# A change to a kernel

A Trainium2 kernel in raw Bass for eight cores. Each change is traced through the code before it is run; then its result is given, and at the end why.

## The inputs

From the reference program:

~~~python
kernel_name = 'mk_prb_d1_jaxref_r4_0fa56d'
~~~

The reference program's inputs, by name, type and shape, before any split over the cores:

~~~text
L0_attn_hidden_states: float32 [1, 2048, 512]
L0_attn_Wq: float32 [512, 512]
L0_attn_Wk: float32 [512, 512]
L0_attn_Wv: float32 [512, 512]
L0_attn_Wo: float32 [512, 512]
L0_attn_Wg1: float32 [16, 512]
L0_attn_Wg2: float32 [512, 16]
L0_attn_o_norm_weight: float32 [16]
L0_ffn_A: float32 [8, 64, 512]
L0_ffn_B: float32 [8, 512, 64]
L0_ffn_Wr: float32 [8, 512]
L0_ffn_br: float32 [8]
~~~

## The kernel

This version passes the check below. Parts that the changes do not touch are left out, as marked.

~~~python
from contextlib import ExitStack
import numpy as np
import concourse.bass as bass
from concourse import mybir
CORES = 8
P = 128
S = 2048
D = 512
NH = 32
HD = 16
HH = HD // 2
CH = 64
NCH = S // CH
# ... lines 14 to 16 left out
KT = D // P
ST = S // P
BW = 512
NB = S // BW
NQ = S // CORES
QT = NQ // P
VW = HD + 1
NPART = 3
SLOTS = 6
KR = SLOTS * HD
PART_ROWS = ((0, 3 * HD), (3 * HD, 5 * HD), (5 * HD, 6 * HD))
RING = 4
HB = 4
NHB = NH // HB
# ... lines 31 to 41 stand in the diff
AX = mybir.AxisListType
Q_AT = {"C": 0, "D": CH, "B": 2 * CH, "A": 3 * CH}
KEYS = {"A": (192, 512), "B": (128, 1024), "C": (64, 1536), "D": (0, 2048)}
RUN0 = [("B", i) for i in range(2)] + [("C", i) for i in range(3)]
RUN1 = [("A", 0)] + [("D", i) for i in range(4)]
NP_ = len(RUN0)
assert all(KEYS[q][1] == BW * sum(1 for r in RUN0 + RUN1 if r[0] == q) for q in "ABCD")
# ... lines 49 to 58 left out
GROUPS = [[[1, 2], [3, 4]], [[5, 0, 9], [6, 7, 10]], [[8, 11, 12, 13], [14, 15]]]
NG = len(GROUPS)
# ... lines 61 to 77 left out
TURN_BANK = 6
# ... lines 79 to 92 left out
def unit_width(u):
    return BW if UNITS[u][0] else NQ
# ... lines 95 to 97 left out
def merge_after(h):
    if h in (NH - HB, NH):
        return h // HB - 1
    if HB < h < NH - HB and h % HB == 2:
        return h // HB - 1
    return None
assert [merge_after(_h) for _h in range(NH + 1) if merge_after(_h) is not None] == list(range(NHB))
def gates_at(h):
    bt = (h + 7) // HB
    return bt if (h + 7) % HB == 0 and 2 <= bt < NHB else None
S1_USES = []
for _h in range(NH):
    for _n in range(NP_):
        if _n == 2 and _h >= 2 and gates_at(_h - 2) is not None:
            S1_USES.append(("gates", gates_at(_h - 2)))
        S1_USES.append((_h, _n))
def s1_at(h, n):
    return S1_USES.index((h, n))
MISC_USES = [("low rank", 0), ("km turned", 0), ("km ordered", 0), ("logits", 0), ("km turned", 1), ("km ordered", 1), ("gates", 0), ("gates", 1), ("masks", 0),
             ("max", 0)]
for _h in range(NH + 1):
    if 1 <= _h + 1 < NH:
        MISC_USES.append(("max", _h + 1))
    if merge_after(_h) is not None:
# ... lines 122 to 124 left out
def masks_at(h):
    return misc_at("masks", 0) if h < HB else misc_at("max", h - 2)
def rows_of(h):
    return (h, h + 2) if h and HB <= h + 2 < NH else (h,)
def build(nc, x, xt, xq, wqkv, wlr, wg2, wo, wa, wb, onorm, br, rope, ropeq, krows, cbias, fut, perm, identf, identb, tri,
          own, pick, sel, means, out):
    q_parts = nc.dram_tensor("q_parts", (NPART, NH, HD, NQ), BF16, kind="Internal").ap()
    k_parts = nc.dram_tensor("k_parts", (NPART, NH, HD, S), BF16, kind="Internal").ap()
    m_parts = nc.dram_tensor("m_parts", (NH, HD, NPART, NCH), BF16, kind="Internal").ap()
# ... lines 134 to 136 left out
    with ExitStack() as ctx:
        def sb(name, shape, dt):
            return ctx.enter_context(nc.sbuf_tensor(name, shape, dt))
        def sem(name):
            return ctx.enter_context(nc.semaphore(name))
        ps = ctx.enter_context(nc.psum_tensor("ps", [P, 8, BW], F32))
# ... lines 143 to 145 left out
        def carve(stage, words):
            at = place[stage]
            place[stage] = at + words
            assert place[stage] <= ARENA, (stage, place)
            return arena[:, at:at + words]
        xh = sb("xh", [P, 2, KT, BW], F32R)
        xl = sb("xl", [P, 2, KT, BW], F32R)
        wh = sb("wh", [P, 2, KT, D], F32R)
        wl = sb("wl", [P, 2, KT, D], F32R)
        xnq = sb("xnq", [P, KT, NQ], F32)
        idf = sb("idf", [P, P], F32)
# ... lines 157 to 162 left out
        lr = sb("lr", [P, NQ], F32)
# ... lines 164 to 166 left out
        qstack = sb("qstack", [P, NH, NQ], BF16)
        mstack = sb("mstack", [P, NH, NCH], BF16)
        maskq = sb("maskq", [P, NH, QT, NCH], BF16)
        raw = vall[:, 0:2 * KT * D].rearrange("p (w k n) -> p w k n", w=2, k=KT)
        tokens = qstack[:].rearrange("p h c -> p (h c)").bitcast(F32).rearrange("p (s t d) -> p s t d", s=2, d=D)
        x_sb, xt_sb = tokens[:, 0], tokens[:, 1]
        early = vall[:, 2 * KT * D:4 * KT * D].rearrange("p (s t d) -> p s t d", s=2, d=D)
# ... lines 174 to 178 left out
        wq_sb = carve("A", KT * D).rearrange("p (k n) -> p k n", k=KT)
# ... lines 180 to 183 left out
        csq = carve("A", 2 * NQ).rearrange("p (k c) -> p k c", k=2)
# ... lines 185 to 196 left out
        wg2_sb = carve("A", D)
# ... lines 198 to 205 left out
        stage = carve("B", 2 * HB * NQ).rearrange("p (s c) -> p s c", s=2 * HB)
        sq_first = carve("B", KT * NQ)
        hw = sq_first.rearrange("p (t n) -> p t n", t=QT)
        assert place["B"] == KT * D + 4 * 2 * BW
        sig = carve("B", KT * NQ).rearrange("p (k c) -> p k c", k=KT)
        merged = carve("B", 2 * NQ).rearrange("p (s c) -> p s c", s=2)
        GW = NCH + TOPK
        gate = carve("B", HB * QT * GW).rearrange("p (h t c) -> p h t c", h=HB, t=QT)
        ghit = carve("B", HB * QT * GW).rearrange("p (h t c) -> p h t c", h=HB, t=QT)
        top8 = carve("B", HB * QT * 8).rearrange("p (h t c) -> p h t c", h=HB, t=QT)
# ... lines 216 to 218 left out
        means_sb = carve("B", 2 * 32).rearrange("p (s k) -> p s k", s=2)
        onorm_sb = carve("B", 2)
        scratch = carve("B", 1)
        norm = carve("B", QT * NH).rearrange("p (t n) -> p t n", t=QT)
        wo_sb = carve("B", KT * D).rearrange("p (k n) -> p k n", k=KT)
        xres = carve("B", QT * D).rearrange("p (t d) -> p t d", t=QT)
        u_sb = carve("B", KT * NQ).rearrange("p (k c) -> p k c", k=KT)
        assert place["B"] >= 8704 + 2 * NPART * BW
        wb_sb = carve("B", KT * D).rearrange("p (k n) -> p k n", k=KT)
        esum = carve("B", QT * D).rearrange("p (t d) -> p t d", t=QT)
        hm = stage[:, 0:KT, :]
# ... lines 230 to 237 stand in the diff
        woh, wol = wh[:, 1], wl[:, 1]
        zh, zl = xh[:, 1, :, 0:NQ], xl[:, 1, :, 0:NQ]
        ld_x = [sem(f"ld_x{i}") for i in range(NB)]
        ld_xt = [sem(f"ld_xt_{i}") for i in range(2)]
        ld_xt0 = [sem(f"ld_xt0_{i}") for i in range(KT)]
        mean_set = sem("mean_set")
        w_mean = sem("w_mean")
# ... lines 245 to 297 left out
        s1_read = sem("s1_read")
# ... lines 299 to 301 left out
        exp_done = sem("exp_done")
# ... lines 303 to 311 left out
        hm_done = sem("hm_done")
        g_done = sem("g_done")
        sig_done = sem("sig_done")
        e_done = sem("e_done")
        e_read = sem("e_read")
        res_ready = sem("res_ready")
        sq_done = sem("sq_done")
# ... lines 319 to 331 stand in the diff
        wo_high = sem("wo_high")
        wo_split = sem("wo_split")
        o_done = sem("o_done")
        o_read = sem("o_read")
        st_o = sem("st_o")
        def pbank(u, half):
            return ps[:, 2 + (2 * u + half) % 4, 0:unit_width(u)]
        S1 = [ps[:, b, :] for b in range(2)]
        def s2_pair(i):
            b = 2 + 2 * (i % 2)
            return ps[:, b:b + 2, :].rearrange("p b c -> p (b c)")
        PV = ps[:, 6, 0:NQ]
        MISC = ps[:, 7, :]
        MISCB = MISC.bitcast(BF16)
        block = ctx.enter_context(nc.Block())
        def lowest(ops, eng, v):
# ... lines 348 to 350 left out
            ops.tensor_tensor(parts[:, v % 4, :, 2, 0:wd], rot[:, v % 4, :, 0:wd], parts[:, v % 4, :, 1, 0:wd],
                              ALU.subtract).then_inc(lo_done, 1)
        def residual(ops, eng, v):
# ... lines 354 to 358 left out
            ops.tensor_tensor(rot[:, v % 4, :, 0:wd], rot[:, v % 4, :, 0:wd], parts[:, v % 4, :, 0, 0:wd],
                              ALU.subtract).then_inc(res_done, 1)
        def masked(ops, eng, bt):
            eng.wait_ge(tk_step, 3 * bt + 3)
            mq = maskq[:, HB * bt:HB * bt + HB, :, :]
            ops.tensor_scalar(mq, ghit[:, :, :, 0:NCH], HIT, MASK, ALU.is_lt, ALU.mult).then_inc(mk_step, 1)
            eng.wait_ge(mk_step, bt + 1)
            ops.tensor_tensor(mq, mq, fut_sb[:].unsqueeze(1).broadcast_to((P, HB, QT, NCH)), ALU.add).then_inc(mask_ready, 1)
        @block.sync
        def _(sp):
# ... lines 369 to 382 left out
            sp.dma_start(idf[:], identf).then_inc(ld_id, 16)
# ... lines 384 to 390 left out
            sp.dma_start(wg2_sb[0:HD, :], wg2).then_inc(ld_gate, 16)
# ... lines 392 to 401 left out
            def load_parts(dst, src, done):
                for a, (r0, r1) in enumerate(PART_ROWS):
                    n = (r1 - r0) // HD
                    sp.dma_start(dst[r0:r1], src[a].unsqueeze(1).broadcast_to((HD, n) + tuple(src.shape[2:]))).then_inc(done, 16)
# ... lines 406 to 430 left out
            def load_means(g):
                sp.wait_ge(st_km[g], 16)
                for a, (r0, r1) in enumerate(PART_ROWS):
                    n = (r1 - r0) // HD
# ... lines 435 to 437 left out
            def load_queries(g):
                for s, n in slot_uses(0, g):
                    sp.wait_ge(st_part[s], 32 * n)
                for r0, r1 in PART_ROWS:
                    n = (r1 - r0) // HD
# ... lines 443 to 454 left out
            sp.dma_start(kstack[KR:P, :, :], krows.unsqueeze(1).broadcast_to((NCH, RING, S))).then_inc(ld_rows, 16)
# ... lines 456 to 474 left out
            sp.dma_start(xres, xqr).then_inc(ld_res, 16)
            for dst, src in ((sel_sb, sel), (means_sb, means), (onorm_sb, onorm), (wo_sb, wo)):
                sp.dma_start(dst, src).then_inc(ld_b, 16)
            for h in range(NH - RING):
                sp.wait_ge(s2_done, NG * (h + 1))
                load_stack(h + RING)
            for t in range(QT):
                sp.wait_ge(o_read, t + 1)
                sp.dma_start(outr[:, t, :], osb[:, t, :]).then_inc(st_o, 16)
            sp.wait_ge(st_o, 16 * QT)
        @block.tensor
        def _(pe):
# ... lines 487 to 549 left out
            def v_tile(t):
                n, at = t // 4, t % 4 * P
# ... lines 552 to 575 left out
            def gate_products(dst, bt):
                for r in range(HB):
                    for t in range(QT):
                        h, at = HB * bt + r, (QT * r + t) * NCH
# ... lines 580 to 582 left out
            def first_gates(bt):
                misc_free("gates", bt)
                pe.wait_ge(ld_m[0], 96)
                gate_products(MISC, bt).then_inc(misc_done, 1)
            def gates(bt):
                i = s1_at("gates", bt)
                wait(pe, s1_read, i - 1)
# ... lines 590 to 593 left out
            def first_masks():
                pe.wait_ge(mask_ready, 1)
                misc_free("masks", 0)
                for h in range(HB):
                    for t in range(QT):
                        at = (QT * h + t) * P
                        mm = pe.transpose(MISCB[KR:P, at:at + P], maskq[:, h, t, :], idb[:], tile_position=(0, KR))
                mm.then_inc(misc_done, 1)
            def max_rows(h):
                heads = rows_of(h)
                pe.wait_ge(mask_ready, heads[-1] // HB + 1)
                pe.wait_ge(mx_ready, h + 1)
                misc_free("max", h)
                for n, i in enumerate(heads):
                    for t in range(QT):
                        at = (QT * n + t) * P
                        mm = pe.transpose(MISCB[KR:P, at:at + P], maskq[:, i, t, :], idb[:], tile_position=(0, KR))
                mm.then_inc(misc_done, 1)
            def merge(bt):
                pe.wait_ge(pv_read, HB * (bt + 1))
# ... lines 614 to 618 left out
            def piece(h, n):
                i = s1_at(h, n)
                wait(pe, s1_read, i - 1)
# ... lines 622 to 626 left out
                for quad in range(4):
                    q, r = (RUN0, RUN1)[quad // 2][n]
                    at, o = 32 * quad, S1[i % 2][32 * quad:32 * quad + 32, :]
# ... lines 630 to 632 left out
                for quad in range(4):
                    at, o = 32 * quad, S1[i % 2][32 * quad:32 * quad + 32, :]
# ... lines 635 to 637 left out
            def scores(h, g):
                i = NG * h + g
                wait(pe, exp_done, i - 1)
# ... lines 641 to 652 left out
            def values(h, g):
                i = NG * h + g
                pe.wait_ge(exp_done, i + 1)
# ... lines 656 to 662 left out
            def turn_means(g):
                pe.wait_ge(ks_done, key_sums_before(UNITS.index((1, g, NB - 1)) + 1))
                misc_free("km turned", g)
                for i in range(2 * g, 2 * g + 2):
                    mm = pe.transpose(MISC[0:NCH, i * P:(i + 1) * P], ksum[:, i, :], idf[:])
                mm.then_inc(misc_done, 1)
            def order_means(g):
                misc_free("km ordered", g)
                for i in range(2 * g, 2 * g + 2):
                    mm = pe.matmul(MISC[:, i * NCH:(i + 1) * NCH], kmT[0:NCH, i * P:(i + 1) * P], perm_sb[0:NCH, :],
# ... lines 673 to 677 left out
            def gate_factor():
                pe.wait_ge(proj_read, NU)
                pe.wait_ge(ld_gate, 32)
                for j in range(KT):
                    pe.matmul(ps[:, 2 + j // 2, (j % 2) * NQ:(j % 2 + 1) * NQ], wg2_sb[0:HD, j * P:(j + 1) * P], lr[0:HD, :],
# ... lines 683 to 728 left out
            def expert(t):
# ... lines 730 to 732 left out
                for k in range(KT):
                    if t == 0:
                        pe.wait_ge(wa_split, k + 1)
                    for a, b in ((xnh, wah), (xnh, wal), (xnl, wah)):
                        mm = pe.matmul(ps[:, 2 + t, :], a[:, k, t * P:(t + 1) * P], b[:, k, :],
                                       start=(k == 0 and a is xnh and b is wah), stop=(k == KT - 1 and a is xnl))
                mm.then_inc(h_done, 1)
            def turn_hidden(t):
                pe.wait_ge(hw_done, t + 1)
                for j in range(KT):
                    mm = pe.transpose(ps[:, 4 + t, j * P:(j + 1) * P], hw[:, t, j * P:(j + 1) * P], idf[:])
                mm.then_inc(ht_done, 1)
            def expert_output(t, k):
# ... lines 746 to 748 left out
                mm = pe.matmul(ps[:, 4 + t, :], hm[:, k, t * P:(t + 1) * P], wb_sb[:, k, :], start=(k == 0), stop=(k == KT - 1))
# ... lines 750 to 766 left out
            expert_output(0, 3)
            max_rows(0)
            piece(1, 1)
            expert_output(1, 0)
            piece(1, 2)
            expert_output(1, 1)
            piece(1, 3)
# ... lines 774 to 810 stand in the diff
                if h + 2 < NH:
                    piece(h + 2, 0)
                if h >= 1:
                    values(h - 1, 1)
                if h + 2 < NH:
# ... lines 816 to 821 stand in the diff
                    scores(h, 1)
                    scores(h, 2)
                if h + 2 < NH:
                    piece(h + 2, 2)
                if h + 1 < NH:
# ... lines 827 to 837 stand in the diff
                    piece(h + 2, 4)
                if merge_after(h) is not None:
# ... lines 840 to 853 stand in the diff
                act.wait_ge(ln_step, 3 * n + 3)
                nc.scalar.activation(rstd[:, n, :], rstd[:, n, :], ACT.Sqrt).then_inc(ln_sqrt, 1)
            def token_high(b, k):
                if b == 0:
                    act.wait_ge(ld_xt0[k], 16)
                else:
                    act.wait_ge(ld_xt[b % 2], 16 * ((b + 1) // 2))
                if b > 1 and k == 0:
                    act.wait_ge(v_done, 4 * (b - 1))
                nc.scalar.copy(xh[:, b % 2, k, :], xt_of(b)[:, k, :]).then_inc(xh_done, 1)
            def weight_high(k):
                act.wait_ge(w_centred, k + 1)
                nc.scalar.copy(wh[:, 0, k, :], raw[:, 0, k, :]).then_inc(wh_done, 1)
            def query_rows():
                act.wait_ge(tp_done, 1)
                turned = ps[:, TURN_BANK:TURN_BANK + 2, :].rearrange("p b (k c) -> p (b k) c", c=NQ)
                nc.scalar.copy(xnq[:, :, 0:CH], turned[:, :, CH:2 * CH])
                nc.scalar.copy(xnq[:, :, CH:2 * CH], turned[:, :, 0:CH])
                nc.scalar.copy(xnq[:, :, 2 * CH:NQ], turned[:, :, 2 * CH:NQ]).then_inc(xnq_ready, 1)
            def v_copy(t):
# ... lines 874 to 878 left out
                nc.scalar.activation(v4[:, :, t, 0:HD], ps[:, V_BANKS[t % len(V_BANKS)], :].rearrange("p (h d) -> p h d", h=NH),
                                     ACT.Copy, scale=rstd[:, t // 4, t % 4:t % 4 + 1]).then_inc(v_read, 1)
            def high(u):
# ... lines 882 to 885 left out
                nc.scalar.copy(parts[:, u % 4, :, 0, 0:wd], rot[:, u % 4, :, 0:wd]).then_inc(hi_done, 1)
            def middle(u):
                wd = unit_width(u)
                act.wait_ge(res_done, u + 1)
                nc.scalar.copy(parts[:, u % 4, :, 1, 0:wd], rot[:, u % 4, :, 0:wd]).then_inc(mid_done, 1)
            act.wait_ge(mean_set, 1)
            nc.scalar.activation(mv[:, 0, 0:1], mean_sb[:, 0:1], ACT.Sqrt).then_inc(sqrt_loaded, 1)
# ... lines 893 to 896 left out
            for i in range(2):
                act.wait_ge(w_centred, KT + i + 1)
                nc.scalar.copy(wh[:, 1, 2 * i:2 * i + 2, :].rearrange("p k n -> p (k n)"),
# ... lines 900 to 932 left out
            nc.scalar.copy(lr[0:24, :], MISC[0:24, 0:NQ]).then_inc(misc_read, 1)
            def turned_means(g):
                act.wait_ge(misc_done, misc_at("km turned", g) + 1)
                nc.scalar.copy(kmT[0:NCH, 2 * g * P:(2 * g + 2) * P], MISC[0:NCH, 2 * g * P:(2 * g + 2) * P]).then_inc(misc_read, 1)
# ... lines 937 to 948 left out
            nc.scalar.copy(xnh, xnq[:]).then_inc(xn_high, 1)
            v_copy(10)
            v_copy(11)
            nc.scalar.copy(wah, wa_sb).then_inc(wa_high, 1)
            act.wait_ge(rt_step, 3)
            nc.scalar.activation(lexp, lexp, ACT.Exp).then_inc(rt_exp, 1)
            for i in range(2):
                act.wait_ge(g_done, 2 * i + 2)
                nc.scalar.activation(sig[:, 2 * i:2 * i + 2, :].rearrange("p k c -> p (k c)"), ps[:, 2 + i, :],
# ... lines 958 to 960 left out
            def first_mask_rows():
                act.wait_ge(misc_done, misc_at("masks", 0) + 1)
                nc.scalar.copy(qstack[KR:P, 0:HB, :].rearrange("p h c -> p (h c)"), MISCB[KR:P, :]).then_inc(misc_read, 1)
            def max_rows(h):
                act.wait_ge(misc_done, misc_at("max", h) + 1)
                heads = rows_of(h)
                nc.scalar.copy(qstack[KR:P, h:heads[-1] + 1:2, :],
                               MISCB[KR:P, 0:NQ * len(heads)].rearrange("p (h c) -> p h c", c=NQ)).then_inc(misc_read, 1)
            def hidden(i):
                act.wait_ge(ht_done, i + 1)
                nc.scalar.copy(hm[:, :, i * P:(i + 1) * P], ps[:, 4 + i, :].rearrange("p (k c) -> p k c", k=KT)).then_inc(hm_done, 1)
            def expert_sums(t):
                act.wait_ge(e_done, t + 1)
                nc.scalar.copy(esum[:, t, :], ps[:, 4 + t, :]).then_inc(e_read, 1)
            first_mask_rows()
            act.wait_ge(b_init, 1)
            nc.scalar.activation(scratch, idf[:, 0:1], ACT.Exp)
# ... lines 978 to 982 left out
            def exponential(h, g):
                i = NG * h + g
                act.wait_ge(s2_done, i + 1)
                wait(act, pv_done, i - PROBS + 1)
                nc.scalar.activation(prob[:, i % PROBS, 0:WIDTH[g]], s2_pair(i)[:, 0:WIDTH[g]], ACT.Exp,
                                     scale=float(HD) ** -0.5).then_inc(exp_done, 1)
            def evacuate(h):
                act.wait_ge(pv_done, NG * (h + 1))
                if h >= 2 * HB:
                    act.wait_ge(misc_done, misc_at("merge", h // HB - 2) + 1)
                nc.scalar.copy(stage[:, h % (2 * HB), :], PV).then_inc(pv_read, 1)
# ... lines 994 to 1007 stand in the diff
                if h and merge_after(h - 1) is not None:
                    merged_rows(merge_after(h - 1))
# ... lines 1010 to 1016 stand in the diff
                    max_rows(h + 1)
# ... lines 1018 to 1033 stand in the diff
                dve.wait_ge(w_mean, 1)
                nc.vector.tensor_tensor(raw[:, 0, k, :], raw[:, 0, k, :], ps[:, W_MEAN[0], :], ALU.subtract).then_inc(w_centred, 1)
            def centre_pair(i):
                dve.wait_ge(w_mean, 2)
                nc.vector.tensor_tensor(raw[:, 1, 2 * i:2 * i + 2, :], raw[:, 1, 2 * i:2 * i + 2, :],
                                        ps[:, W_MEAN[1], :].unsqueeze(1).broadcast_to((P, 2, D)), ALU.subtract).then_inc(w_centred, 1)
            def statistics(n):
                dve.wait_ge(ld_x[n], 16)
                for t in range(4):
                    cp = nc.vector.bn_stats(stats[:, t, :], x_of(n)[:, t, :])
                cp.then_inc(ln_step, 1)
                dve.wait_ge(ln_step, 3 * n + 1)
                for t in range(4):
                    cp = nc.vector.bn_aggr(mv[:, t, :], stats[:, t, :])
                cp.then_inc(ln_step, 1)
                dve.wait_ge(ln_step, 3 * n + 2)
                nc.vector.tensor_scalar(rstd[:, n, :], mv[:, :, 1], LN_EPS, None, ALU.add).then_inc(ln_step, 1)
            def inverse_deviations(n):
                dve.wait_ge(ln_sqrt, n + 1)
                nc.vector.reciprocal(rstd[:, n, :], rstd[:, n, :]).then_inc(ln_inv, 1)
            def normalise_queries():
                dve.wait_ge(ln_inv, 1)
                for t in range(QT):
                    cp = nc.vector.tensor_scalar(x_sb[:, t, :], x_sb[:, t, :], mv[:, t, 0:1], rstd[:, 0, t:t + 1],
                                                 ALU.subtract, ALU.mult)
                cp.then_inc(xq_ready, 1)
            def fold(n):
                dve.wait_ge(ld_rope[n % 2], 16 * (n // 2 + 1))
                dve.wait_ge(spread_done, n + 1)
                nc.vector.tensor_tensor(cs[:, n % 2], cs[:, n % 2], ps[:, ROW_BANK, :].unsqueeze(1).broadcast_to((P, 2, BW)),
                                        ALU.mult).then_inc(folded, 1)
            def route():
# ... lines 1066 to 1069 left out
                nc.vector.tensor_tensor(
                    lg[:, :, 0:NE], MISC[:, 0:48].rearrange("p (t r) -> p t r", t=QT)[:, :, 16:16 + NE],
                    br_sb.unsqueeze(1).broadcast_to((P, QT, NE)), ALU.add).then_inc(misc_read, 1)
# ... lines 1073 to 1075 left out
                for t in range(QT):
                    cp = nc.vector.match_replace(lghit[:, t, :], lmax8[:, t, :], lg[:, t, :], HIT)
                cp.then_inc(rt_step, 1)
                nc.vector.tensor_tensor(lexp, lg[:, :, 0:NE], lmax8[:, :, 0:1].broadcast_to((P, QT, NE)),
                                        ALU.subtract).then_inc(rt_step, 1)
            def route_weight():
                dve.wait_ge(rt_exp, 1)
                nc.vector.tensor_reduce(lsum, lexp, AX.X, ALU.add).then_inc(rt_step, 1)
                dve.wait_ge(rt_step, 4)
                nc.vector.tensor_scalar(lsum, lsum, float(RANK), None, ALU.mult).then_inc(rt_step, 1)
                dve.wait_ge(rt_step, 5)
                nc.vector.reciprocal(lsum, lsum).then_inc(rt_step, 1)
                dve.wait_ge(rt_step, 6)
                nc.vector.scalar_tensor_tensor(out=ew[:], in0=lghit[:, :, 0:NE], scalar=HIT,
                                               in1=lsum.unsqueeze(2).broadcast_to((P, QT, NE)),
                                               op0=ALU.is_equal, op1=ALU.mult).then_inc(rt_step, 1)
            def weight_low(k):
                dve.wait_ge(wh_done, k + 1)
                nc.vector.tensor_tensor(wl[:, 0, k, :], raw[:, 0, k, :], wh[:, 0, k, :].bitcast(F32), ALU.subtract).then_inc(wl_done, 1)
            def token_low(b, k):
                n = KT * b + k
                dve.wait_ge(xh_done, n + 1)
                nc.vector.tensor_tensor(xl[:, b % 2, k, :], xt_of(b)[:, k, :], xh[:, b % 2, k, :].bitcast(F32),
                                        ALU.subtract).then_inc(x_split, 1)
            def rotate(u):
# ... lines 1101 to 1112 left out
                nc.vector.tensor_tensor(pr[:, 0], lo, cos, ALU.mult)
                nc.vector.tensor_tensor(pr[:, 1], hi, sin, ALU.mult)
                nc.vector.tensor_tensor(pr[:, 2], lo, sin, ALU.mult)
                nc.vector.tensor_tensor(pr[:, 3], hi, cos, ALU.mult).then_inc(proj_read, 1)
            def key_sums(v):
                w, g, n = UNITS[v]
                dve.wait_ge(rot_done, v + 1)
                nc.vector.tensor_reduce(ksum[:, 2 * g:2 * g + 2, 8 * n:8 * n + 8],
                                        rot[:, v % 4].rearrange("p a (c k) -> p a c k", k=CH), AX.X,
                                        ALU.add).then_inc(ks_done, 1)
            nc.vector.memset(mean_sb, 1.0 / D).then_inc(mean_set, 1)
# ... lines 1124 to 1166 left out
            def split_means(g):
                at = misc_at("km ordered", g)
                dve.wait_ge(misc_done, at + 1)
                here = slice(2 * g, 2 * g + 2)
                sums = MISC[:, 2 * g * NCH:(2 * g + 2) * NCH].rearrange("p (i c) -> p i c", i=2)
                nc.vector.tensor_scalar(kmp[:, here, 0, :], sums, 1.0 / CH, None, ALU.mult).then_inc(km_step, 1)
                dve.wait_ge(km_step, 4 * g + 1)
                nc.vector.scalar_tensor_tensor(out=kmean[:, here, :], in0=sums, scalar=1.0 / CH, in1=kmp[:, here, 0, :],
                                               op0=ALU.mult, op1=ALU.subtract).then_inc(km_step, 1)
                nc.vector.scalar_tensor_tensor(out=kmp[:, here, 1, :], in0=sums, scalar=1.0 / CH, in1=kmp[:, here, 0, :],
                                               op0=ALU.mult, op1=ALU.subtract).then_inc(misc_read, 1)
                dve.wait_ge(km_step, 4 * g + 2)
                dve.wait_ge(misc_read, at + 1)
                nc.vector.tensor_tensor(kmp[:, here, 2, :], kmean[:, here, :], kmp[:, here, 1, :], ALU.subtract).then_inc(km_step, 2)
# ... lines 1181 to 1189 left out
            nc.vector.tensor_tensor(xnl, xnq[:], xnh.bitcast(F32), ALU.subtract).then_inc(xn_split, 1)
            nc.vector.memset(gate[:, :, :, NCH:GW], SENT)
            dve.wait_ge(ld_const, 16 * 6)
            def biased(bt):
                if bt < 2:
                    i, done, read, src = misc_at("gates", bt), misc_done, misc_read, MISC
                else:
                    i, done, read = s1_at("gates", bt), s1_done, s1_read
# ... lines 1198 to 1200 left out
                nc.vector.tensor_tensor(gate[:, :, :, 0:NCH], src[:, 0:HB * QT * NCH].rearrange("p (h t c) -> p h t c", h=HB, t=QT),
                                        cbias_sb[:].unsqueeze(1).broadcast_to((P, HB, QT, NCH)), ALU.add).then_inc(read, 1)
            def largest(bt, r):
                if r == 0 and bt < 2:
                    dve.wait_ge(misc_read, misc_at("gates", bt) + 1)
                elif r == 0:
                    dve.wait_ge(s1_read, s1_at("gates", bt) + 1)
                for t in range(QT):
                    cp = nc.vector.max(top8[:, r, t, :], gate[:, r, t, 0:NCH])
                if r == HB - 1:
                    cp.then_inc(tk_step, 1)
            def chosen(bt, r):
# ... lines 1213 to 1217 left out
                for t in range(QT):
                    cp = nc.vector.match_replace(ghit[:, r, t, :], top8[:, r, t, :], gate[:, r, t, :], HIT)
                if r == HB - 1:
                    cp.then_inc(tk_step, 1)
            def piece(h, n):
                i = s1_at(h, n)
                dve.wait_ge(s1_done, i + 1)
                nc.vector.tensor_reduce(mxp[:, h % 2, n:n + 1], S1[i % 2], AX.X, ALU.max).then_inc(s1_read, 1)
            def maxima_own(h):
                dve.wait_ge(s1_read, s1_at(h, NP_ - 1) + 1)
                nc.vector.tensor_tensor(mxs, mxp[:, h % 2, :].unsqueeze(1).broadcast_to((P, QT, NP_)), pick_sb[:],
                                        ALU.add).then_inc(mx_step, 1)
# ... lines 1230 to 1233 left out
            def weigh(t):
                dve.wait_ge(h_done, t + 1)
                dve.wait_ge(rt_step, 7)
                nc.vector.tensor_tensor(hw[:, t, :].rearrange("p (e r) -> p e r", e=NE),
                                        ps[:, 2 + t, :].rearrange("p (e r) -> p e r", e=NE),
                                        ew[:, t, :].unsqueeze(2).broadcast_to((P, NE, RANK)), ALU.mult).then_inc(hw_done, 1)
            for bt in range(2):
                biased(bt)
                for r in range(HB):
                    largest(bt, r)
                for r in range(HB):
# ... lines 1245 to 1248 left out
            dve.sem_inc(b_init, 1)
            weigh(0)
            weigh(1)
            for n in range(NP_):
                piece(0, n)
            maxima_own(0)
            piece(1, 0)
# ... lines 1256 to 1273 stand in the diff
                nc.vector.tensor_copy(stage[:, h % (2 * HB), :], PV).then_inc(pv_read, 1)
            for h in range(NH + 1):
                if h + 2 < NH:
                    piece(h + 2, 0)
                if h + 1 < NH:
                    maxima_own(h + 1)
                if h + 2 < NH:
# ... lines 1281 to 1283 left out
                bt, step = (h + 7) // HB, (h + 7) % HB
                gating = 2 <= bt < NHB
                if gating and step == 0:
                    biased(bt)
                if gating:
                    for r in range(2 * (step % 2), 2 * (step % 2) + HB // 2):
                        if step < 2:
                            largest(bt, r)
                        else:
                            chosen(bt, r)
                for n in range(2, NP_):
                    if h + 2 < NH:
                        piece(h + 2, n)
# ... lines 1297 to 1322 stand in the diff
                pool.wait_ge(wh_done, KT + i + 1)
                nc.gpsimd.tensor_tensor(wl[:, 1, 2 * i:2 * i + 2, :].rearrange("p k n -> p (k n)"),
                                        raw[:, 1, 2 * i:2 * i + 2, :].rearrange("p k n -> p (k n)"),
                                        wh[:, 1, 2 * i:2 * i + 2, :].rearrange("p k n -> p (k n)").bitcast(F32),
                                        ALU.subtract).then_inc(wlv_done, 1)
            pool.wait_ge(wlv_done, 2)
            pool.wait_ge(wl_done, KT)
            pool.wait_ge(x_split, 2 * KT)
            pool.wait_ge(ln_step, 3 + 1)
            nc.gpsimd.memset(v4[:, :, :, HD:VW], 1.0).then_inc(ones_set, 1)
            def rotation_sums(u):
# ... lines 1334 to 1337 left out
                nc.gpsimd.tensor_tensor(rot[:, u % 4, 0, 0:wd], pr[:, 0], pr[:, 1], ALU.subtract)
                nc.gpsimd.tensor_tensor(rot[:, u % 4, 1, 0:wd], pr[:, 2], pr[:, 3], ALU.add).then_inc(rot_done, 1)
# ... lines 1340 to 1364 left out
            for k in range(KT):
                nc.gpsimd.tensor_tensor(wal[:, k, :], wa_sb[:, k, :], wah[:, k, :].bitcast(F32), ALU.subtract).then_inc(wa_split, 1)
# ... lines 1367 to 1370 left out
            nc.gpsimd.tensor_tensor(xres, xres, esum, ALU.add).then_inc(res_ready, 1)
            def gated(bt):
# ... lines 1373 to 1377 left out
                nc.gpsimd.tensor_tensor(merged[:, e, :], merged[:, e, :], onorm_sb[:, e:e + 1].broadcast_to((P, NQ)),
                                        ALU.mult).then_inc(u_step, 1)
                pool.wait_ge(u_step, bt + j + 1)
                if e == 0:
                    nc.gpsimd.tensor_tensor(u_sb[:, j, :], merged[:, e, :], sig[:, j, :], ALU.mult).then_inc(u_done, 1)
                else:
                    nc.gpsimd.tensor_tensor(merged[:, e, :], merged[:, e, :], sig[:, j, :], ALU.mult).then_inc(u_step, 1)
                    pool.wait_ge(u_step, bt + j + 2)
                    nc.gpsimd.tensor_tensor(u_sb[:, j, :], u_sb[:, j, :], merged[:, e, :], ALU.add).then_inc(u_done, 1)
            for bt in range(2, NHB):
                masked(nc.gpsimd, pool, bt)
                if bt >= 3:
                    gated(bt - 3)
                if bt == 2:
                    pool.wait_ge(ld_b, 16 * 4)
                    pool.wait_ge(v_done, ST)
# ... lines 1394 to 1401 stand in the diff
    import concourse.bacc as bacc
    from concourse.bass_utils import run_bass_kernel_spmd
    bf = ml_dtypes.bfloat16
    def tiled(w):
        return np.ascontiguousarray(w.reshape(KT, P, -1).transpose(1, 0, 2))
    x = np.asarray(L0_attn_hidden_states).reshape(NCH, CH, D)
    halves = np.arange(D).reshape(2, 16, 2, HH).transpose(0, 2, 1, 3).reshape(-1)
# ... lines 1409 to 1411 left out
    inv = (np.float32(1.0) / np.float32(10000.0) ** (np.arange(0, HD, 2, dtype=np.float32) / np.float32(HD))).astype(np.float32)
    after = np.arange(CH)[None, :] > np.arange(CH)[:, None]
    tri = np.tile(np.where(after, MASK, 0.0), (2, 1)).astype(bf)
    full, none, late = np.full((CH, CH), MASK), np.zeros((CH, CH)), np.where(after.T, MASK, 0.0)
    own = np.stack([np.block([[full, late], [late, none]]),
                    np.block([[late, full], [none, late]])], axis=1).astype(bf)
# ... lines 1418 to 1426 left out
    for e in range(2):
        for r in range(4):
            sel[32 * r:32 * r + HD, e, HD * e:HD * e + HD] = np.eye(HD)
            sel[32 * r + HD, e, HD - HD * e:2 * HD - HD * e] = 1.0
            means[32 * r + HD * e:32 * r + HD * e + HD, e, 2 * r + e] = 1.0 / HD
            means[32 * r + HD - HD * e, e, 2 * r + e] = RMS_EPS
            onorm[32 * r + HD * e:32 * r + HD * e + HD, e] = np.asarray(L0_attn_o_norm_weight).reshape(HD)
    rows = np.arange(D).reshape(KT, 2, HB, HD).transpose(0, 2, 1, 3).reshape(-1)
    shared = {
        "wqkv": wqkv, "wlr": wlr, "wg2": np.ascontiguousarray(np.asarray(L0_attn_Wg2).T[:, rows]),
        "wo": tiled(np.asarray(L0_attn_Wo).T[rows]), "wa": tiled(np.asarray(L0_ffn_A).reshape(NE * RANK, D).T),
        "wb": tiled(np.asarray(L0_ffn_B).transpose(0, 2, 1).reshape(NE * RANK, D)),
# ... lines 1439 to 1447 left out
    for c in range(CORES):
# ... lines 1449 to 1458 left out
        maps.append({
            "x": np.ascontiguousarray(x[keys].reshape(S, D)), "xt": tiled(x[keys].reshape(S, D).T), "xq": np.ascontiguousarray(x[mine].reshape(NQ, D)),
# ... lines 1461 to 1468 left out
    out = nc.dram_tensor("out", (NQ, D), F32, kind="ExternalOutput").ap()
    build(nc, *args, out)
    r = run_bass_kernel_spmd(nc, maps, core_ids=list(range(CORES)))
    y = np.empty((NCH, CH, D), np.float32)
    for c in range(CORES):
        y[queries[c]] = r.results[c]["out"].reshape(QT * 2, CH, D)
    return y.reshape(1, S, D)
~~~

## The check

Each version is built for the chip and then run in the instruction-level simulator with its race detector on. The run must end, and the outputs must be finite and agree with the reference within bounds. A version can fail by a data race, a semaphore race, a deadlock, NaN or inf, wrong values, a read of memory that it has not written, or a refusal by the build. The simulator fills memory that was never written with NaN and refuses most reads of bytes that still belong to an earlier tile. The race detector takes semaphore waits and drains, with what follows from them, as order. Queue order serves between TensorE's matmuls and transposes, except in the row-tile case below; on another engine it does not order a compute instruction's write after an earlier compute instruction's read, whatever the distance. It also counts as data races, when nothing orders them, two engines on one PSUM bank and 32-partition quadrant, reads included; two matmuls from different row tiles of one tiling mode into one bank and quadrant; and two Pool instructions in which different Q7 cores both read or both write the same 16 partitions, the cores being counted from each operand's start partition. A wait on an engine's compute instruction covers its earlier compute instructions. Most reads of SBUF or PSUM bytes last written under another tensor's name are refused, padding included.

## Change 1, to the kernel above

~~~diff
--- before.py
+++ after.py
@@ -31,11 +31,13 @@
 NEG = -1e30
 MASK = -float(2 ** 46)
 SENT = 3.0e38
+RSQRT_GUESS = 0x5f3759df
 HIT = 2.0e38
 RMS_EPS = 1e-6
 LN_EPS = 1e-5
 F32 = mybir.dt.float32
 BF16 = mybir.dt.bfloat16
+I32 = mybir.dt.int32
 F32R = mybir.dt.float32r
 ALU = mybir.AluOpType
 ACT = mybir.ActivationFunctionType
@@ -230,8 +232,8 @@
         late = qstack[:].rearrange("p h c -> p (h c)").bitcast(F32)
         sq_at = [sq_first[:, NQ * i:NQ * (i + 1)] for i in range(NHB // 2)] + [late[:, NQ * i:NQ * (i + 1)] for i in range(NHB // 2)]
         z = late[:, KT * NQ:2 * KT * NQ].rearrange("p (k c) -> p k c", k=KT)
-        wide = late[:, 3 * KT * NQ:3 * KT * NQ + QT * D].rearrange("p (t n) -> p t n", t=QT)
-        ms_sb = late[:, 2 * KT * NQ:2 * KT * NQ + NQ]
+        wide = late[:, 2 * KT * NQ:2 * KT * NQ + QT * D].rearrange("p (t n) -> p t n", t=QT)
+        newton = late[:, 3 * KT * NQ:3 * KT * NQ + 3 * QT * NH].rearrange("p (s t n) -> p s t n", s=3, t=QT)
         osb = late[:, 2 * KT * NQ:2 * KT * NQ + QT * D].rearrange("p (t d) -> p t d", t=QT)
         wah, wal = xh[:, 0], xl[:, 0]
         xnh, xnl = wh[:, 0, :, 0:NQ], wl[:, 0, :, 0:NQ]
@@ -319,13 +321,14 @@
         u_step = sem("u_step")
         u_done = sem("u_done")
         ms_done = sem("ms_done")
-        ms_read = sem("ms_read")
-        ms_turned = sem("ms_turned")
-        sqrt_done = sem("sqrt_done")
+        root_done = sem("root_done")
+        root_step = sem("root_step")
         sqrt_loaded = sem("sqrt_loaded")
-        norm_step = sem("norm_step")
         norm_done = sem("norm_done")
         wide_done = sem("wide_done")
+        last_step = sem("last_step")
+        last_high = sem("last_high")
+        last_split = sem("last_split")
         z_done = sem("z_done")
         z_high = sem("z_high")
         z_split = sem("z_split")
@@ -774,37 +777,47 @@
             expert_output(1, 2)
             piece(1, 4)
             expert_output(1, 3)
-            def mean_squares(batches):
-                pe.wait_ge(sq_done, max(batches) + 1)
-                for bt in batches:
-                    r = 32 * (bt // 2)
-                    mm = pe.matmul(ps[r:r + 32, 1, 0:NQ], means_sb[:, bt % 2, :], sq_at[bt], start=(bt % 2 == 0),
-                                   stop=(bt % 2 == 1), tile_position=(0, r))
+            def wide_at(j):
+                b, at = ((0, 0), (0, NQ), (1, NQ), (3, 0))[j]
+                return ps[:, b, at:at + NQ]
+            def first_mean_squares():
+                pe.wait_ge(s1_read, len(S1_USES))
+                pe.wait_ge(sq_done, 2 * (KT - 1))
+                for t in range(QT):
+                    for j in range(KT - 1):
+                        for e in range(2):
+                            at = NH * t + 2 * HB * j
+                            mm = pe.matmul(ps[:, 1, at:at + 2 * HB], sq_at[2 * j + e][:, t * P:(t + 1) * P], means_sb[:, e, 0:2 * HB],
+                                           start=(e == 0), stop=(e == 1))
                 mm.then_inc(ms_done, 1)
-            def turn_squares(i):
-                pe.wait_ge(ms_read, i + 1)
-                rows = 32 * (KT - 1 + i)
+            def last_mean_squares():
+                pe.wait_ge(sq_done, NHB)
+                pe.wait_ge(exp_done, NG * NH - 1)
                 for t in range(QT):
-                    mm = pe.transpose(ps[:, i, NQ + t * P:NQ + t * P + rows], ms_sb[0:rows, t * P:(t + 1) * P],
-                                      idf[0:rows, 0:rows])
-                mm.then_inc(ms_turned, 1)
+                    for e in range(2):
+                        at = NH * t + 2 * HB * (KT - 1)
+                        mm = pe.matmul(ps[:, 2, at:at + 2 * HB], sq_at[NHB - 2 + e][:, t * P:(t + 1) * P], means_sb[:, e, 0:2 * HB],
+                                       start=(e == 0), stop=(e == 1))
+                mm.then_inc(ms_done, 1)
             def widen(j):
                 pe.wait_ge(norm_done, 1 if j < KT - 1 else 2)
-                if j == 2:
-                    pe.wait_ge(exp_done, NG * NH)
                 for t in range(QT):
-                    mm = pe.matmul(ps[:, 2 + j, t * P:(t + 1) * P],
-                                   wide[:, t, P * j:P * j + P], idf[:], start=True, stop=True)
+                    mm = pe.transpose(wide_at(j)[:, t * P:(t + 1) * P],
+                                      wide[:, t, P * j:P * j + P], idf[:])
                 mm.then_inc(wide_done, 1)
-            def output(j):
-                pe.wait_ge(wo_split, 1)
-                pe.wait_ge(z_split, j + 1)
-                for t in range(QT):
-                    for a, b in ((zh, woh), (zh, wol), (zl, woh)):
-                        mm = pe.matmul(ps[:, 6 * t, :], a[:, j, t * P:(t + 1) * P], b[:, j, :], start=(j == 0 and a is zh and b is woh),
-                                       stop=(j == KT - 1 and a is zl))
-                    if j == KT - 1:
-                        mm.then_inc(o_done, 1)
+            def output(j, t):
+                if j == 0:
+                    pe.wait_ge(wo_split, 1)
+                    pe.wait_ge(z_done, KT - 1)
+                if j < KT - 1:
+                    pe.wait_ge(z_split, j + 1)
+                else:
+                    pe.wait_ge(last_split, 1)
+                for a, b in ((zh, woh), (zh, wol), (zl, woh)):
+                    mm = pe.matmul(ps[:, t, :], a[:, j, t * P:(t + 1) * P], b[:, j, :], start=(j == 0 and a is zh and b is woh),
+                                   stop=(j == KT - 1 and a is zl))
+                if j == KT - 1:
+                    mm.then_inc(o_done, 1)
             for h in range(NH + 1):
                 if h < NH:
                     scores(h, 0)
@@ -816,6 +829,10 @@
                     piece(h + 2, 1)
                 if h >= 1:
                     values(h - 1, 2)
+                if h == NH - 2:
+                    first_mean_squares()
+                if h == NH:
+                    output(0, 0)
                 if gates_at(h) is not None:
                     gates(gates_at(h))
                 if h < NH:
@@ -827,11 +844,9 @@
                     max_rows(h + 1)
                 if h + 2 < NH:
                     piece(h + 2, 3)
-                if h == NH - 2:
-                    pe.wait_ge(s1_read, len(S1_USES))
-                    mean_squares([0, 2, 4, 6, 1, 3, 5])
                 if h == NH - 1:
-                    turn_squares(0)
+                    for j in range(KT - 1):
+                        widen(j)
                 if h < NH:
                     values(h, 0)
                 if h + 2 < NH:
@@ -840,14 +855,14 @@
                     merge(merge_after(h))
                 if h == HB - 1:
                     pe.wait_ge(ld_b, 16 * 4)
-            mean_squares([NHB - 1])
-            for j in range(KT - 1):
-                widen(j)
-            turn_squares(1)
-            output(0)
+            output(0, 1)
+            last_mean_squares()
+            output(1, 0)
             widen(KT - 1)
-            for j in range(1, KT):
-                output(j)
+            output(1, 1)
+            for j in range(2, KT):
+                for t in range(QT):
+                    output(j, t)
         @block.scalar
         def _(act):
             def deviations(n):
@@ -994,14 +1009,15 @@
             def merged_rows(bt):
                 act.wait_ge(misc_done, misc_at("merge", bt) + 1)
                 nc.scalar.activation(sq_at[bt], MISC[:, 0:NQ], ACT.Square).then_inc(sq_done, 1)
+                if bt == NHB - 1:
+                    return
                 wait(act, u_done, bt - 1)
                 nc.scalar.copy(merged[:, bt % 2, :], MISC[:, 0:NQ]).then_inc(misc_read, 1)
-            def roots(i):
-                act.wait_ge(ms_turned, i + 1)
-                quarters = slice(0, KT - 1) if i == 0 else slice(KT - 1, KT)
-                turned = ps[:, i, NQ:2 * NQ].rearrange("p (t j n) -> p t j n", t=QT, n=32)
-                nc.scalar.activation(norm.rearrange("p t (j n) -> p t j n", j=KT)[:, :, quarters, :],
-                                     turned[:, :, quarters, 0:2 * HB], ACT.Sqrt).then_inc(sqrt_done, 1)
+            def last_roots():
+                act.wait_ge(ms_done, 2)
+                at = slice(2 * HB * (KT - 1), NH)
+                nc.scalar.activation(norm[:, :, at], ps[:, 2, 0:QT * NH].rearrange("p (t n) -> p t n", t=QT)[:, :, at],
+                                     ACT.Sqrt).then_inc(root_done, 1)
             for h in range(NH + 1):
                 if h < NH:
                     exponential(h, 0)
@@ -1010,7 +1026,7 @@
                 if 1 <= h < NH - 2:
                     evacuate(h - 1)
                 if h == NH:
-                    roots(0)
+                    nc.scalar.activation(scratch, idf[:, 0:1], ACT.Sqrt)
                 if h < NH:
                     exponential(h, 1)
                 if h + 1 < NH:
@@ -1018,16 +1034,9 @@
                 if h < NH:
                     exponential(h, 2)
             merged_rows(NHB - 1)
-            def output_high(j):
-                act.wait_ge(z_done, j + 1)
-                nc.scalar.copy(zh[:, j, :], z[:, j, :]).then_inc(z_high, 1)
-            act.wait_ge(ms_done, 2)
-            nc.scalar.copy(ms_sb[32 * (KT - 1):P, :], ps[32 * (KT - 1):P, 1, 0:NQ]).then_inc(ms_read, 1)
-            output_high(0)
-            roots(1)
-            output_high(1)
-            output_high(2)
-            output_high(3)
+            last_roots()
+            act.wait_ge(z_done, KT)
+            nc.scalar.copy(zh[:, KT - 1, :], z[:, KT - 1, :]).then_inc(last_high, 1)
         @block.vector
         def _(dve):
             def centre(k):
@@ -1256,18 +1265,52 @@
             maxima(0)
             for n in range(1, NP_):
                 piece(1, n)
-            def inverse(i):
-                dve.wait_ge(sqrt_done, i + 1)
-                at = slice(0, 8 * (KT - 1)) if i == 0 else slice(8 * (KT - 1), NH)
-                nc.vector.reciprocal(norm[:, :, at], norm[:, :, at]).then_inc(norm_step, 1)
-                dve.wait_ge(norm_step, i + 1)
+            def wide_at(j):
+                b, at = ((0, 0), (0, NQ), (1, NQ), (3, 0))[j]
+                return ps[:, b, at:at + NQ]
+            def spread_heads(part, y, at):
                 n = at.stop - at.start
-                nc.vector.tensor_copy(wide[:, :, HD * at.start:HD * at.stop].rearrange("p t (n d) -> p t n d", d=HD),
-                                      norm[:, :, at].unsqueeze(3).broadcast_to((P, QT, n, HD))).then_inc(norm_done, 1)
+                for t in range(QT):
+                    cp = nc.vector.scalar_tensor_tensor(out=wide[:, t, HD * at.start:HD * at.stop].rearrange("p (n d) -> p n d", d=HD),
+                                                        in0=part[:, t].unsqueeze(2).broadcast_to((P, n, HD)), scalar=1.5,
+                                                        in1=y[:, t].unsqueeze(2).broadcast_to((P, n, HD)), op0=ALU.add, op1=ALU.mult)
+                cp.then_inc(norm_done, 1)
+            def inverse_roots():
+                here = slice(0, 2 * HB * (KT - 1))
+                x, minus_half, y = newton[:, 0, :, here], newton[:, 1, :, here], norm[:, :, here]
+                sq = newton[:, 2, :, here]
+                mean = ps[:, 1, 0:QT * NH].rearrange("p (t n) -> p t n", t=QT)[:, :, here]
+                dve.wait_ge(ms_done, 1)
+                nc.vector.tensor_copy(x, mean)
+                nc.vector.tensor_scalar(minus_half, mean, -0.5, None, ALU.mult).then_inc(root_step, 1)
+                dve.wait_ge(root_step, 1)
+                nc.vector.tensor_scalar(sq.bitcast(I32), x.bitcast(I32), 1, None, ALU.logical_shift_right).then_inc(root_step, 1)
+                dve.wait_ge(root_step, 2)
+                nc.vector.tensor_scalar(y.bitcast(I32), sq.bitcast(I32), -1, RSQRT_GUESS, ALU.mult, ALU.add).then_inc(root_step, 1)
+                for i in range(3):
+                    dve.wait_ge(root_step, 3 * i + 3)
+                    nc.vector.tensor_tensor(sq, y, y, ALU.mult).then_inc(root_step, 1)
+                    dve.wait_ge(root_step, 3 * i + 4)
+                    nc.vector.tensor_tensor(sq, sq, minus_half, ALU.mult).then_inc(root_step, 1)
+                    dve.wait_ge(root_step, 3 * i + 5)
+                    if i < 2:
+                        nc.vector.scalar_tensor_tensor(out=y, in0=sq, scalar=1.5, in1=y, op0=ALU.add, op1=ALU.mult).then_inc(root_step, 1)
+                    else:
+                        spread_heads(sq, y, here)
             def normed(j):
-                dve.wait_ge(wide_done, j + 1)
-                dve.wait_ge(u_done, 2 * j + 2)
-                nc.vector.tensor_tensor(z[:, j, :], ps[:, 2 + j, 0:NQ], u_sb[:, j, :], ALU.mult).then_inc(z_done, 1)
+                dve.wait_ge(wide_done, max(j + 1, 2))
+                if j < KT - 1:
+                    dve.wait_ge(u_done, 2 * j + 2)
+                else:
+                    dve.wait_ge(last_step, 2)
+                nc.vector.tensor_tensor(z[:, j, :], wide_at(j), u_sb[:, j, :], ALU.mult).then_inc(z_done, 1)
+            def gate_last():
+                dve.wait_ge(sq_done, NHB)
+                dve.wait_ge(u_done, NHB - 1)
+                nc.vector.scalar_tensor_tensor(out=merged[:, 1, :], in0=MISC[:, 0:NQ], scalar=onorm_sb[:, 1:2], in1=sig[:, KT - 1, :],
+                                               op0=ALU.mult, op1=ALU.mult).then_inc(last_step, 1)
+                dve.wait_ge(last_step, 1)
+                nc.vector.tensor_tensor(u_sb[:, KT - 1, :], u_sb[:, KT - 1, :], merged[:, 1, :], ALU.add).then_inc(last_step, 1)
             def evacuate(h):
                 dve.wait_ge(pv_done, NG * (h + 1))
                 dve.wait_ge(misc_done, misc_at("merge", h // HB - 2) + 1)
@@ -1297,26 +1340,25 @@
                 if NH - 2 <= h < NH:
                     evacuate(h - 1)
                 if h == NH - 2:
-                    dve.wait_ge(ms_done, 1)
-                    nc.vector.tensor_copy(ms_sb[0:32 * (KT - 1), :], ps[0:32 * (KT - 1), 1, 0:NQ]).then_inc(ms_read, 1)
+                    inverse_roots()
+                if h == NH - 1:
+                    for j in range(KT - 1):
+                        normed(j)
             evacuate(NH - 1)
-            def output_low(j):
-                dve.wait_ge(z_high, j + 1)
-                nc.vector.tensor_tensor(zl[:, j, :], z[:, j, :], zh[:, j, :].bitcast(F32), ALU.subtract).then_inc(z_split, 1)
-            inverse(0)
-            normed(0)
-            normed(1)
-            output_low(0)
-            inverse(1)
-            normed(2)
-            output_low(1)
-            normed(3)
-            output_low(2)
-            output_low(3)
+            gate_last()
+            dve.wait_ge(root_done, 1)
+            at = slice(2 * HB * (KT - 1), NH)
+            nc.vector.reciprocal(norm[:, :, at], norm[:, :, at]).then_inc(last_step, 1)
+            dve.wait_ge(last_step, 3)
+            nc.vector.tensor_copy(wide[:, :, P * (KT - 1):].rearrange("p t (n d) -> p t n d", d=HD),
+                                  norm[:, :, at].unsqueeze(3).broadcast_to((P, QT, 2 * HB, HD))).then_inc(norm_done, 1)
+            normed(KT - 1)
+            dve.wait_ge(last_high, 1)
+            nc.vector.tensor_tensor(zl[:, KT - 1, :], z[:, KT - 1, :], zh[:, KT - 1, :].bitcast(F32), ALU.subtract).then_inc(last_split, 1)
             dve.wait_ge(res_ready, 1)
             for t in range(QT):
                 dve.wait_ge(o_done, t + 1)
-                nc.vector.tensor_tensor(osb[:, t, :], ps[:, 6 * t, :], xres[:, t, :], ALU.add).then_inc(o_read, 1)
+                nc.vector.tensor_tensor(osb[:, t, :], ps[:, t, :], xres[:, t, :], ALU.add).then_inc(o_read, 1)
         @block.gpsimd
         def _(pool):
             for i in range(2):
@@ -1394,8 +1436,15 @@
                     nc.gpsimd.tensor_copy(woh, wo_sb).then_inc(wo_high, 1)
                     pool.wait_ge(wo_high, 1)
                     nc.gpsimd.tensor_tensor(wol, wo_sb, woh.bitcast(F32), ALU.subtract).then_inc(wo_split, 1)
-            for bt in range(NHB - 3, NHB):
+            def split_quarter(j):
+                pool.wait_ge(z_done, j + 1)
+                nc.gpsimd.tensor_copy(zh[:, j, :], z[:, j, :]).then_inc(z_high, 1)
+                pool.wait_ge(z_high, j + 1)
+                nc.gpsimd.tensor_tensor(zl[:, j, :], z[:, j, :], zh[:, j, :].bitcast(F32), ALU.subtract).then_inc(z_split, 1)
+            for bt in range(NHB - 3, NHB - 1):
                 gated(bt)
+            for j in range(KT - 1):
+                split_quarter(j)
 def kernel(L0_attn_hidden_states, L0_attn_Wq, L0_attn_Wk, L0_attn_Wv, L0_attn_Wo, L0_attn_Wg1, L0_attn_Wg2,
            L0_attn_o_norm_weight, L0_ffn_A, L0_ffn_B, L0_ffn_Wr, L0_ffn_br):
     import ml_dtypes
~~~

### Trace

1. The diff in order.
- Constants `RSQRT_GUESS` and `I32` are added.
- In `late`, `wide` moves to word 2048 and `newton` (192 words) is new at 3072; `ms_sb` goes.
- Semaphores `ms_read`, `ms_turned`, `sqrt_done`, `norm_step` go; `root_done`, `root_step`, `last_step`, `last_high`, `last_split` come.
- PE: `mean_squares`/`turn_squares` become `first_mean_squares` (bank 1, h=30) and `last_mean_squares` (bank 2). `widen` becomes a transpose into `wide_at` (banks 0, 0, 1, 3), with j=0..2 at h=31. `output(j, t)` uses banks 0 and 1.
- ACT: `merged_rows(7)` skips its copy; `last_roots`, a dummy `Sqrt`, and one `zh` copy.
- DVE: `inverse_roots`, `gate_last`, and `normed(0..2)` at h=31.
- Pool: `gated(7)` goes and `split_quarter(0..2)` comes.

2. Space in `late`. `qstack` is 32*256 bf16, so 4096 words per partition, 128 per head. `sq_at[4..7]` takes 0..1023, `z` 1024..2047, `wide` 2048..3071 (heads 16-23), `newton` 3072..3263 (heads 24 and 25). `osb` shares words with `wide`. Nothing overflows, and all are views of `qstack`, so the name is the same.

3. Could heads 24/25 still be in use when `newton` is written? DVE first waits `ms_done` 1. That increment is on a PE matmul at h=30, after `scores(29, 2)`, and PE matmuls complete in order. The ACT writes of those heads' mask rows preceded their scores. `wide` and `z` follow the same wait. Closed.

4. First mean squares. The output is `[tokens, 8]` at `at = NH*t + 8j`: 0, 8, 16 for t=0 and 32, 40, 48 for t=1. For each, e=0 starts and e=1 accumulates immediately after. A later `first_mm` clears bits in bank 1 but not data (the Trainium skill, PSUM page), and no group is open across another. The stationary operand is 128x128 and the moving one `means_sb[:, e, 0:8]`. Columns 2r+e are exactly the nonzero ones in `means`, so 8 suffice. `sq_done` 6 covers batches 0..5, the ones used.

5. Bank 1 is `S1[1]`. Is it free? `s1_read` must reach `len(S1_USES)`. The last piece is (31, 4), issued at h=29 on both PE and DVE; the last gates use is at h=24. DVE therefore completes the count without anything from PE's h=30. No cycle, and no row-tile matmul or DVE read is left in the bank.

6. Head order. `rows` permutes each quarter to (r, e, d), so position 2r+e holds partitions 32r+16e onward. Mean column 8j+2r+e is spread over `wide` columns 128j+16(2r+e). Transposing gives feature row 32r+16e+d, matching `u_sb[:, j]`.

7. Newton arithmetic. The shift halves the positive float's bit pattern. The guess is `-1 * sq + 0x5f3759df`. Is int32 in an fp32 ALU fatal? The Trainium skill's VectorE page says exact only below 2^24. Values near 5e8 to 1.6e9 are rounded to within about a hundred units, against 2^23 per binade: negligible next to the guess's own few percent error. The result stays below 2^31 and positive. Each round is y*(1.5 - 0.5*x*y*y); three rounds take about 3e-2 to 2e-3, 5e-6 and the fp32 floor. The shift is in raw-bit mode with integer scalar 1, separate from the arithmetic instruction, so the two kinds are not mixed.

8. `root_step` by hand: half 1, shift 2, guess 3. i=0 waits 3, 4, 5 and reaches 6; i=1 waits 6, 7, 8 and reaches 9; i=2 waits 9, 10, 11, and `spread_heads(sq, y, here)` applies the last (sq+1.5)*y directly into `wide`. Every rewrite of `sq` or `y` follows a wait on its last reader: the guess reads `sq` and increments to 3 before y*y overwrites it. The uncounted `tensor_copy(x, mean)` is covered by the next counted instruction. All SBUF inputs start at partition 0, and `spread_heads` uses three-dimensional patterns per t.

9. `widen(0..2)` at h=31. It waits `norm_done` 1, after DVE has read `mean` from bank 1, so the write to bank 1 at column 256 meets no reader. Bank 0 takes j=0 and j=1. `normed(j)` waits `max(j + 1, 2)`: for j=0 that is 2, so bank 0 is not read while j=1 is being written. j=2 waits 3. fp32 transposes with `idf` have matching dtypes.

10. Deadlock near h=31? PE issues `values(30, 2)` before `widen(0)`, so DVE's `evacuate(30)` (pv_done 93) precedes `normed(0)` safely. `values(31, 0)` follows `widen`, and its `pv_read` comes from that same evacuation, ahead of `normed`. `normed(2)` needs `u_done` 6, that is `gated(5)`, whose merged rows ACT copies at h=27. At h=30, `evacuate(29)` precedes `inverse_roots`, and `values(29, 2)` precedes `first_mean_squares`. No cycle.

11. `output(0, 0)` at h=32 writes bank 0 and `output(0, 1)` bank 1. Both wait `z_done` 3, so DVE's reads of both banks are over. `z_split` 1 comes from Pool after `gated(6)`, which depends on merge 6 at h=28. Groups in banks 0 and 1 start once each; later quarters accumulate. The interleaved products of `last_mean_squares` and `widen(3)` go to banks 2 and 3, and those of `merge(7)` to bank 7.

12. Bank 2 and 3 reuse. i=94 is even, so banks 2-3; i=95 uses 4-5. The wait `NG * NH - 1` = 95 covers exponentials 0..94. It suffices for `last_mean_squares`, and for `widen(3)` behind it in bank 3. ACT reads bank 2 after `ms_done` 2, and nothing writes bank 2 later.

13. `gate_last`. Does DVE meet ACT in bank 7? `sq_done` 8 is ACT's Square on `MISC`, and the second copy is now returned past, so ACT is out of the bank. `u_done` 7 means `gated(0..6)`: `merged[:, 1]`, last read by `gated(5)`, is free and `u_sb[:, 3]` holds the even half. `onorm_sb` and `sig` are ordered through Pool, which waited `ld_b` 64 and has read `sig[:, 3]`. One PSUM tensor input, so it is legal. The missing `misc_read` is the last MISC use and no printed later wait needs it.

14. Last quarter. `last_step` goes 1, 2, then 3 at the reciprocal after `root_done`; `norm_done` 2, `wide_done` 4, `z_done` 4, ACT's copy, `last_high`, `last_split`, `output(3, t)`. `widen(3)` sits before `output(1, 1)`, whose wait is on Pool's `z_split` 2, already independent. Columns 24:32 of `norm` are disjoint from `here`.

15. Splits. `zh`/`zl` quarters 0..2 are written by Pool, with `z_high` j+1 between write and read; all operands start at partition 0, so each core keeps its partitions. Each of `z_done`, `z_high`, `z_split`, `last_step` and `norm_done` has one incrementing engine, so there is no mixed count. `osb[:, 0]` overwrites `wide` only after `o_done` 1, behind every widen. The dummy `Sqrt` rewrites `scratch` long after the first write, with cross-engine waits on ACT's own exponentials between.

16. Weighing. No fault was found. The riskiest new access is PE's bank 0/1 sharing with DVE; `dve.wait_ge(wide_done, max(j + 1, 2))` and `pe.wait_ge(z_done, KT - 1)` close it. What residue there is lies in the integer guess being accepted and evaluated as in step 7. The forecast is a pass.

Verdict before the run: it passes the check (chance of passing: 86 in 100).

### Result

The version passed the check. It also gave the right result on a Trainium2 chip.

## Why change 1 passed

A near version failed with a data race:

~~~text
RaceCondition: Single-core race (core 0)
WRITE(qstack) without proper synchronization with prior op READ(qstack) which is PE instruction #2658, but this WRITE is only synchronized with PE instructions through #2657.
Prior Instruction I-3690 :  PE Matmult wait:S[exp_done]>=90 out=[dt.float32@ps_set+2048:[[4096, 128], [1, 256]]] in=[dt.bfloat16@qstack_set+7680:[[8192, 128], [1, 256]], dt.bfloat16@kstack_set+4736:[[8192, 128], [1, 128]]] start_tensor_calc=True stop_tensor_calc=True tile_size=(128, 128) tile_position=(0, 0) 
[cut]
~~~

From that version to this one:

~~~diff
--- before.py
+++ after.py
@@ -233,6 +233,6 @@
         sq_at = [sq_first[:, NQ * i:NQ * (i + 1)] for i in range(NHB // 2)] + [late[:, NQ * i:NQ * (i + 1)] for i in range(NHB // 2)]
         z = late[:, KT * NQ:2 * KT * NQ].rearrange("p (k c) -> p k c", k=KT)
-        wide = late[:, 3 * KT * NQ:3 * KT * NQ + QT * D].rearrange("p (t n) -> p t n", t=QT)
-        newton = late[:, 2 * KT * NQ:2 * KT * NQ + 3 * QT * NH].rearrange("p (s t n) -> p s t n", s=3, t=QT)
+        wide = late[:, 2 * KT * NQ:2 * KT * NQ + QT * D].rearrange("p (t n) -> p t n", t=QT)
+        newton = late[:, 3 * KT * NQ:3 * KT * NQ + 3 * QT * NH].rearrange("p (s t n) -> p s t n", s=3, t=QT)
         osb = late[:, 2 * KT * NQ:2 * KT * NQ + QT * D].rearrange("p (t d) -> p t d", t=QT)
         wah, wal = xh[:, 0], xl[:, 0]
~~~

The narrowest place is where `spread_heads` writes inside `qstack`. At h=30 PE issues `first_mean_squares()` after `values(h - 1, 2)` but before `scores(h, 1)`. DVE's furthest gate on PE there, `dve.wait_ge(ms_done, 1)`, covers PE through the mean squares, so heads up to 29 are finished while head 30 still has two score groups to run and head 31 all three.

The line that keeps this right is `wide = late[:, 2 * KT * NQ:...]`: words 2048..3071, heads 16 to 23. `newton` takes 3072..3263, heads 24 and half of 25. All of these were last read before `ms_done`.

The near version put `wide` at 3072..4095, heads 24 to 31. Its first three quarters for t=1 are words 3584..3967, and head 30 is 3840..3967. The message names that reader: `qstack_set+7680` is 7680/256 = head 30, and `exp_done>=90` with the wait at i-1 gives i = 91 = 3*30+1, `scores(30, 1)`. The writing instruction is cut off, but the layouts leave one candidate among the moved buffers: in the near version `newton` was in heads 16 and 17 and the last quarter of `wide` for t=1 in head 31, so only the t=1 write of `spread_heads` reaches head 30.

The deciding rule, from the message and the stated check, is that a write needs a wait covering the other engine's earlier read; `ms_done` stops short of that matmul.

The trace in hindsight. The forecast was right. Step 3 decided it: `ms_done` 1 lies behind `scores(29, 2)`. Its question named only heads 24/25, but it put `wide` and `z` behind the same wait, and step 2 had placed `wide` in heads 16-23, which the same bound covers. Step 16 ranked the sharing of banks 0 and 1 as riskiest; the near version broke on the `qstack` layout instead.

Step 5 is false in "the last gates use is at h=24": (24+7) % 4 is 3, and `gates_at` last returns a batch at h=21, (21+7)/4 = 7. The wait on `len(S1_USES)` still closes, since 21 precedes 29.

The pass settles the doubt that step 16 left about step 7's integer guess, in the simulator and in the reported chip run, and the orders of steps 9 to 14 for the detector.

To carry over. When new scratch overlays a per-head buffer during the last heads, convert its word range to head numbers and compare the highest with the last head whose reads the gating semaphore covers, taking the producer's issue position within the iteration.
